# A change to a kernel

A Trainium2 kernel in Tile. Each change is traced through the code before it is run; then its result is given, and at the end why.

## The inputs

From the reference program:

~~~python
kernel_name = 'mk_adaln_d1_jaxref_r2_28e614'
~~~

The reference program's inputs, by name, type and shape:

~~~text
L0_attn_u: float32 [4, 1024, 2048]
L0_attn_Lambda_ri: float32 [64, 2]
L0_attn_p_ri: float32 [64, 2]
L0_attn_q_ri: float32 [64, 2]
L0_attn_Vc_ri: float32 [64, 64, 2]
L0_attn_Ct_ri: float32 [1, 64, 2]
L0_attn_Bp: float32 [64, 1]
L0_attn_D: float32 [1]
L0_attn_log_step: float32 [1]
L0_ffn_W: float32 [2048, 2048]
L0_ffn_bias: float32 [2048]
L0_ffn_A: float32 [16, 16, 2048]
L0_ffn_Bf: float32 [16, 2048, 16]
L0_ffn_coeffs: float32 [16]
L0_ffn_scales: float32 [16]
L0_c: float32 [4, 2048]
L0_wmod: float32 [2048, 12288]
~~~

## The kernel

This version passes the check below.

~~~python
from contextlib import ExitStack
import numpy as np
import concourse.bass as bass
import concourse.tile as tile
from concourse import mybir, bass_isa
from concourse.bass import ds
from concourse.masks import make_identity
from concourse._compat import with_exitstack
F32 = mybir.dt.float32
F16 = mybir.dt.float16
I32 = mybir.dt.int32
AF = mybir.ActivationFunctionType
ALU = mybir.AluOpType
AX = mybir.AxisListType
MUL, ADD, SUB = ALU.mult, ALU.add, ALU.subtract
PSUM = bass.MemoryType.PSUM
DRAM = bass.MemoryType.DRAM
RED = bass_isa.ReduceOp
P = 128
D = 2048
NB = 4
NC = D // P
HC = NC // 2
NU = 16
LNMAX = 46.0
FP_TOP = 4096.0
class Net:
    def __init__(self, ctx, tc, io):
        self.ctx, self.tc, self.nc, self.io = ctx, tc, tc.nc, io
        self.cst = ctx.enter_context(tc.tile_pool(name="cst", bufs=1))
        self.dram = ctx.enter_context(tc.tile_pool(name="scr", bufs=1, space=DRAM))
        self.acc = ctx.enter_context(tc.tile_pool(name="acc", bufs=5, space=PSUM))
        self.tps = ctx.enter_context(tc.tile_pool(name="tps", bufs=2, space=PSUM))
        self.mps = ctx.enter_context(tc.tile_pool(name="mps", bufs=1, space=PSUM))
    def const(self, name, shape, dt=F32):
        return self.cst.tile(shape, dt, tag=name, name=name)
    def pow2(self, pool, m, n, name, top=FP_TOP):
        v = self.nc.vector
        s = pool.tile([P, n], F32, tag=name + "_s", name=name + "_s")
        inv = pool.tile([P, n], F32, tag=name + "_i", name=name + "_i")
        v.tensor_scalar(inv, m, 1e-30, None, ALU.max)
        v.tensor_scalar(inv.bitcast(I32), inv.bitcast(I32), 0x7F800000, None, ALU.bitwise_and)
        v.tensor_scalar(inv, inv, 1.0 / top, None, MUL)
        v.reciprocal(s, inv)
        return s, inv
    def allmax(self, pool, m, n, name):
        r = pool.tile([P, n], F32, tag=name + "_r", name=name + "_r")
        self.nc.gpsimd.partition_all_reduce(r, m, P, RED.absmax)
        return r
    def rstd(self, pool, var, out, n, name):
        v = self.nc.vector
        ve = pool.tile([P, n], F32, tag=name + "_v", name=name + "_v")
        t = pool.tile([P, n], F32, tag=name + "_t", name=name + "_t")
        v.tensor_scalar(ve, var, 1e-5, None, ADD)
        self.nc.scalar.activation(t, ve, AF.Sqrt)
        v.reciprocal(out, t)
        v.tensor_tensor(t, out, out, MUL)
        v.tensor_tensor(t, t, ve, MUL)
        v.tensor_scalar(t, t, -0.5, 1.5, MUL, ADD)
        v.tensor_tensor(out, out, t, MUL)
    def s4(self, pool):
        nc, io = self.nc, self.io
        v = nc.vector
        tt, tsc, stt = v.tensor_tensor, v.tensor_scalar, v.scalar_tensor_tensor
        def T(shape, name, dt=F32):
            return pool.tile(shape, dt, tag=name, name=name)
        vec = T([P, 4, 2], "s4vec")
        vc = T([P, 64, 2], "s4vc")
        for h in range(2):
            hp = slice(64 * h, 64 * h + 64)
            nc.scalar.dma_start(out=vec[hp, 0, :], in_=io["Lambda_ri"])
            nc.scalar.dma_start(out=vec[hp, 1, :], in_=io["p_ri"])
            nc.scalar.dma_start(out=vec[hp, 2, :], in_=io["q_ri"])
            nc.scalar.dma_start(out=vec[hp, 3, :], in_=io["Ct_ri"].rearrange("o n c -> (o n) c"))
            nc.scalar.dma_start(out=vc[hp], in_=io["Vc_ri"])
        bp = T([P, 64], "s4bp")
        nc.sync.dma_start(out=bp, in_=io["Bp"].rearrange("m o -> (m o)").partition_broadcast(P))
        ls = T([P, 1], "s4ls")
        nc.sync.dma_start(out=ls, in_=io["log_step"].partition_broadcast(P))
        cs = T([P, 2, D], "s4cs")
        nc.sync.dma_start(out=cs, in_=io["t_cs"].partition_broadcast(P))
        csk = T([P, 2, 16], "s4csk")
        nc.sync.dma_start(out=csk, in_=io["t_csk"])
        tw = T([P, 2, 16, 16], "s4tw")
        nc.sync.dma_start(out=tw, in_=io["t_tw"])
        dft = T([P, 2, P], "s4dft")
        nc.sync.dma_start(out=dft, in_=io["t_dft"])
        z = T([P, 4], "s4z")
        mag = 12582912.0
        tsc(z[:, 0:1], ls, -1.4426950408889634, mag, MUL, ADD)
        tsc(z[:, 0:1], z[:, 0:1], mag, None, SUB)
        stt(z[:, 1:2], z[:, 0:1], -0.693359375, ls, MUL, SUB)
        stt(z[:, 1:2], z[:, 0:1], 2.12194440e-4, z[:, 1:2], MUL, ADD)
        co = [1 / 5040, 1 / 720, 1 / 120, 1 / 24, 1 / 6, 0.5, 1.0, 1.0]
        tsc(z[:, 2:3], z[:, 1:2], co[0], co[1], MUL, ADD)
        for c in co[2:]:
            tsc(z[:, 2:3], z[:, 2:3], z[:, 1:2], c, MUL, ADD)
        tsc(z[:, 3:4], z[:, 0:1], 128.0, 8388608.0, ADD, MUL)
        zi = T([P, 1], "s4zi", I32)
        v.tensor_copy(zi, z[:, 3:4])
        ts2 = T([P, 1], "s4ts")
        tt(ts2, z[:, 2:3], zi.bitcast(F32), MUL)
        vb = T([P, 2, 64], "s4vb")
        bq = T([P, 2], "s4bq")
        for c in range(2):
            tt(vb[:, c, :], vc[:, :, c], bp, MUL)
        v.tensor_reduce(bq, vb, AX.X, ADD)
        coef = T([P, 8], "s4coef")
        t8 = T([P, 8], "s4t8")
        lo, hi = slice(0, 64), slice(64, 128)
        lam, pv, qv, ct = (vec[:, i, :] for i in range(4))
        for i, (x, y) in enumerate(((ct, bq), (ct, pv), (qv, bq), (qv, pv))):
            re, im = t8[:, 2 * i : 2 * i + 1], t8[:, 2 * i + 1 : 2 * i + 2]
            tt(re, x[:, 0:1], y[:, 0:1], MUL)
            stt(re, x[:, 1:2], y[:, 1:2], re, MUL, ADD)
            tt(im, x[:, 1:2], y[:, 0:1], MUL)
            stt(im, x[:, 0:1], y[:, 1:2], im, MUL, SUB)
        t8v = t8.rearrange("p (v c) -> p v c", c=2)
        cov = coef.rearrange("p (v c) -> p v c", c=2)
        v.tensor_copy(coef[lo], t8[lo])
        tsc(cov[hi, :, 0], t8v[hi, :, 1], -1.0, None, MUL)
        v.tensor_copy(cov[hi, :, 1], t8v[hi, :, 0])
        nl = T([P, 2], "s4nl")
        tsc(nl, lam, -1.0, None, MUL)
        fa = T([P, 2], "s4fa")
        v.tensor_copy(fa[lo, 0:1], nl[lo, 0:1])
        v.tensor_copy(fa[hi, 0:1], lam[hi, 1:2])
        v.memset(fa[lo, 1:2], 0.0)
        tsc(fa[hi, 1:2], ts2[hi], -1.0, None, MUL)
        rp = self.mps.tile([P, 16, 8], F32, tag="m", name="s4rp")
        w = 512
        for c0 in range(0, D, w):
            cc, sc = cs[:, 0, ds(c0, w)], cs[:, 1, ds(c0, w)]
            wi = pool.tile([P, w], F32, tag="s4wi", name="s4wi", bufs=2)
            wr = pool.tile([P, w], F32, tag="s4wr", name="s4wr", bufs=2)
            nu = pool.tile([P, w], F32, tag="s4nu", name="s4nu", bufs=2)
            tsc(wi, sc, ts2, None, MUL)
            stt(wi, cc, nl[:, 1:2], wi, MUL, ADD)
            nc.scalar.activation(wr, cc, AF.Square, scale=nl[:, 0:1])
            tsc(nu, sc, fa[:, 1:2], None, MUL)
            stt(nu, cc, fa[:, 0:1], nu, MUL, ADD)
            nc.scalar.activation(wi, wi, AF.Square)
            tt(wr, wr, wi, ADD)
            v.reciprocal(wr, wr)
            tt(nu, nu, wr, MUL)
            for c in range(w // P):
                g = c0 // P + c
                nc.tensor.matmul(
                    rp[:, g, :], nu[:, ds(P * c, P)], coef,
                    start=(g == 0), stop=(g == NC - 1), skip_group_check=True,
                )
        r = T([P, 8, 16], "s4R")
        v.tensor_copy(r.rearrange("p v k -> p k v"), rp)
        ck, sk = csk[:, 0, :], csk[:, 1, :]
        n16 = [0]
        def new():
            n16[0] += 1
            return T([P, 16], f"s4q{n16[0]}")
        def cmul(xr, xi, yr, yi, conj=False):
            zr, zm, t, u = new(), new(), new(), new()
            tt(zr, xr, yr, MUL)
            tt(t, xi, yi, MUL)
            tt(zr, zr, t, ADD if conj else SUB)
            tt(zm, xi, yr, MUL)
            tt(u, xr, yi, MUL)
            tt(zm, zm, u, SUB if conj else ADD)
            return zr, zm
        mr, mi = cmul(r[:, 2], r[:, 3], r[:, 4], r[:, 5])
        dr, di, d2, t = new(), new(), new(), new()
        tt(dr, ck, r[:, 6], MUL)
        tsc(dr, dr, 1.0, None, ADD)
        tt(di, ck, r[:, 7], MUL)
        tt(d2, dr, dr, MUL)
        tt(t, di, di, MUL)
        tt(d2, d2, t, ADD)
        v.reciprocal(d2, d2)
        tt(d2, d2, ck, MUL)
        qr, qi = cmul(mr, mi, dr, di, conj=True)
        tt(qr, qr, d2, MUL)
        tt(qi, qi, d2, MUL)
        tt(qr, r[:, 0], qr, SUB)
        tt(qi, r[:, 1], qi, SUB)
        ar, ai = cmul(ck, sk, qr, qi)
        def bc(x):
            return x.unsqueeze(1).to_broadcast([P, 16, 16])
        zz = T([P, 2, 16], "s4zz")
        w1, w2 = T([P, 16, 16], "s4w1"), T([P, 16, 16], "s4w2")
        for o, (x, y, op) in enumerate(((ar, ai, SUB), (ai, ar, ADD))):
            tt(w1, tw[:, 0], bc(x), MUL)
            tt(w2, tw[:, 1], bc(y), MUL)
            tt(w1, w1, w2, op)
            v.tensor_reduce(zz[:, o, :], w1, AX.X, ADD)
        kp = self.mps.tile([P, 16], F32, tag="m", name="s4kp")
        for c in range(2):
            nc.tensor.matmul(kp, dft[:, c, :], zz[:, c, :], start=(c == 0), stop=(c == 1))
        return kp
    def toeplitz(self, pool):
        nc, v = self.nc, self.nc.vector
        kk = pool.tile([P, 16], F32, tag="kk", name="kk")
        kp = self.s4(pool)
        v.tensor_copy(kk, kp)
        dt = pool.tile([1, 1], F32, tag="dt", name="dt")
        nc.sync.dma_start(out=dt, in_=self.io["D"].unsqueeze(0))
        v.tensor_tensor(kk[0:1, 0:1], kk[0:1, 0:1], dt, ADD)
        m = pool.tile([P, 1], F32, tag="km", name="km")
        v.tensor_reduce(m, kk, AX.X, ALU.max, apply_absolute_value=True)
        s, self.kinv = self.pow2(self.cst, self.allmax(pool, m, 1, "km"), 1, "ks")
        v.tensor_scalar(kk, kk, s, None, MUL)
        kd = self.dram.tile([P + D], F32, tag="kd", name="kd")
        z = pool.tile([1, P], F32, tag="kz", name="kz")
        v.memset(z, 0.0)
        nc.sync.dma_start(out=kd[0:P].unsqueeze(0), in_=z)
        nc.sync.dma_start(out=kd[P:].rearrange("(a b) -> a b", b=16), in_=kk)
        rows = self.dram.tile([P * (P + D)], F32, tag="kr", name="kr")
        nc.sync.dma_start(out=rows.rearrange("(s n) -> s n", s=P), in_=kd.partition_broadcast(P))
        kb = pool.tile([P, D], F32, tag="kb", name="kb")
        src = bass.AP(tensor=rows.tensor, offset=rows.offset + P, ap=[[P + D - 1, P], [1, D]])
        nc.sync.dma_start(out=kb, in_=src)
        kv = kb.rearrange("p (m e t) -> p m e t", e=2, t=P)
        ev, od = kv[:, :, 0, :], kv[:, :, 1, :]
        self.kf = []
        for f in range(3):
            hi = self.kpool.tile([P, HC * P], F16, tag=f"kh{f}", name=f"kh{f}")
            lo = self.kpool.tile([P, HC * P], F16, tag=f"kl{f}", name=f"kl{f}")
            h3, l3 = (x.rearrange("p (m t) -> p m t", t=P) for x in (hi, lo))
            if f == 0:
                src = ev
            else:
                src = pool.tile([P, HC, P], F32, tag="kdif", name="kdif")
                if f == 1:
                    v.tensor_scalar(src[:, 0:1], ev[:, 0:1], -1.0, None, MUL)
                    v.tensor_tensor(src[:, 1:], od[:, 0 : HC - 1], ev[:, 1:], SUB)
                else:
                    v.tensor_tensor(src, od, ev, SUB)
            v.tensor_copy(h3, src)
            v.tensor_tensor(l3, src, h3, SUB)
            self.kf.append((hi, lo))
    def prep_mod(self, pool):
        nc, v = self.nc, self.nc.vector
        c = pool.tile([P, NB, 16], F32, tag="mc", name="mc")
        nc.sync.dma_start(out=c, in_=self.io["c"].rearrange("b (p j) -> p b j", j=16))
        th = pool.tile([P, NB, 16], F32, tag="mth", name="mth")
        nc.scalar.activation(th, c, AF.Tanh, scale=0.5)
        v.tensor_scalar(th, th, 0.5, 0.5, MUL, ADD)
        v.tensor_tensor(th, th, c, MUL)
        self.sct = self.const("sct", [P, 16, 8, NB])
        v.tensor_copy(
            self.sct.rearrange("p j r b -> p r b j"),
            th.unsqueeze(1).to_broadcast([P, 8, NB, 16]),
        )
    def mod_begin(self):
        self.modps = self.mps.tile([P, 512], F32, tag="m", name="modps")
    def mod_load(self, pool, sec, j):
        w = pool.tile([P, D], F32, tag="wm", name="wm")
        src = self.io["wmod"].rearrange("(p j) n -> p j n", j=16)
        self.nc.sync.dma_start(out=w, in_=src[:, j, ds(sec * D, D)])
        return w
    def mod_mm(self, w, j):
        for g in range(4):
            self.nc.tensor.matmul(
                self.modps[32 * g : 32 * g + 32, :],
                self.sct[:, j].rearrange("p r b -> p (r b)"),
                w[:, ds(512 * g, 512)],
                start=(j == 0), stop=(j == 15), skip_group_check=True,
            )
    def mod_column(self, pool, name, plus_one):
        nc, v = self.nc, self.nc.vector
        row = pool.tile([P, 512], F32, tag="mg0", name="mrow")
        nc.scalar.copy(row, self.modps)
        ps = self.tps.tile([P, 4, P], F32, tag="t", name="mtp")
        for c in range(4):
            nc.tensor.transpose(ps[:, c, :], row[:, ds(P * c, P)], self.ident)
        col = self.const(name, [P, NC, NB])
        src = ps.rearrange("p c (q r) -> p q c r", r=32)[:, :, :, 0:NB]
        dst = col.rearrange("p (q c) b -> p q c b", c=4)
        v.tensor_scalar(dst, src, plus_one, None, ADD)
        return col
    def mod_gate(self, pool, name, bias=None):
        nc, v = self.nc, self.nc.vector
        g = pool.tile([P, 512], F32, tag="mg0", name="mg0")
        v.tensor_copy(g, self.modps)
        m = pool.tile([P, 512], F32, tag="mg1", name="mg1")
        nc.scalar.activation(m, g, AF.Abs)
        v.tensor_scalar(m, m, 0.25, None, ALU.max)
        v.tensor_scalar(g, g, 0.0, 2.0, ALU.is_ge, MUL)
        v.scalar_tensor_tensor(g, g, 1.0, m, SUB, MUL)
        outs = [g]
        if bias is not None:
            bt = pool.tile([P, 512], F32, tag="mg2", name="mg2")
            for q in range(4):
                nc.sync.dma_start(out=bt[32 * q : 32 * q + 32], in_=bias[ds(512 * q, 512)].partition_broadcast(32))
            v.tensor_tensor(bt, bt, g, MUL)
            outs.append(bt)
        res = []
        for i, t in enumerate(outs):
            dr = self.dram.tile([NB, D], F32, tag=f"{name}{i}", name=f"{name}{i}")
            for q in range(4):
                nc.sync.dma_start(out=dr[:, ds(512 * q, 512)], in_=t[32 * q : 32 * q + NB])
            res.append(dr)
        return res
    def fold_scale(self, pool, mul, add, name, winv=None):
        v = self.nc.vector
        if winv is not None:
            for t in (mul, add):
                v.tensor_tensor(t, t, winv.unsqueeze(2).to_broadcast([P, NC, NB]), MUL)
        b = pool.tile([P, 2, NB], F32, tag="fsb", name="fsb")
        for i, t in enumerate((mul, add)):
            v.tensor_reduce(b[:, i, :], t.rearrange("p c b -> p b c"), AX.X, ALU.max, apply_absolute_value=True)
        m = pool.tile([P, NB], F32, tag="fsm", name="fsm")
        v.scalar_tensor_tensor(m, b[:, 0, :], LNMAX, b[:, 1, :], MUL, ADD)
        s, inv = self.pow2(self.cst, self.allmax(pool, m, NB, name), NB, name)
        for t in (mul, add):
            v.tensor_tensor(t, t, s.unsqueeze(1).to_broadcast([P, NC, NB]), MUL)
        return inv
    def prep_lora(self, pool, tmp):
        nc, v, io = self.nc, self.nc.vector, self.io
        ws = pool.tile([P, 2, 2], F32, tag="lws", name="lws")
        for i, n in enumerate(("coeffs", "scales")):
            x = io[n]
            for k in range(2):
                src = bass.AP(tensor=x.tensor, offset=x.offset + 8 * k, ap=[[1, 8], [0, 16], [1, 1]])
                nc.sync.dma_start(out=ws[:, i, k : k + 1], in_=src)
        a = tmp.tile([P, 2, D], F32, tag="we", name="la")
        nc.sync.dma_start(out=a, in_=io["A"].rearrange("e r d -> (e r) d").rearrange("(k p) d -> p k d", p=P))
        am = pool.tile([P, 2], F32, tag="lam", name="lam")
        v.tensor_reduce(am, a, AX.X, ALU.max, apply_absolute_value=True)
        sa, ia = self.pow2(pool, am, 2, "lsa")
        wt = pool.tile([P, 2], F32, tag="lwt", name="lwt")
        v.tensor_tensor(wt, ws[:, 0, :], ws[:, 1, :], MUL)
        v.tensor_tensor(wt, wt, ia, MUL)
        self.lad = self.dram.tile([HC, P, 2, 2, 2, P], F16, tag="lad", name="lad")
        for k in range(2):
            v.tensor_scalar(a[:, k], a[:, k], sa[:, k : k + 1], None, MUL)
            for h in range(2):
                hl = tmp.tile([P, 2, 1024], F16, tag="wch", name="lah", bufs=2)
                ah = a[:, k, ds(1024 * h, 1024)]
                nc.scalar.copy(hl[:, 0], ah)
                v.tensor_tensor(hl[:, 1], ah, hl[:, 0], SUB)
                for x in range(2):
                    nc.sync.dma_start(
                        out=self.lad[:, :, k, x, h].rearrange("c p d -> p c d"),
                        in_=hl[:, x].rearrange("p (c d) -> p c d", d=P),
                    )
        b = tmp.tile([P, 2, D], F32, tag="we", name="lb")
        nc.sync.dma_start(out=b, in_=io["BfT"].rearrange("(k p) o -> p k o", p=P))
        for k in range(2):
            v.tensor_scalar(b[:, k], b[:, k], wt[:, k : k + 1], None, MUL)
        bm = pool.tile([P, 1], F32, tag="lbm", name="lbm")
        v.tensor_reduce(bm, b, AX.XY, ALU.max, apply_absolute_value=True)
        sb, self.linv = self.pow2(self.cst, self.allmax(pool, bm, 1, "lbm"), 1, "lsb")
        self.bh = pool.tile([P, 2, D], F16, tag="lbh", name="lbh")
        self.bl = pool.tile([P, 2, D], F16, tag="lbl", name="lbl")
        for k in range(2):
            v.tensor_scalar(b[:, k], b[:, k], sb, None, MUL)
            nc.scalar.copy(self.bh[:, k], b[:, k])
            v.tensor_tensor(self.bl[:, k], b[:, k], self.bh[:, k], SUB)
        self.winv = self.const("winv", [P, NC])
        self.wcd = self.dram.tile([2, 7, P, HC, 2, 512], F16, tag="wcd", name="wcd")
    def merge(self, pool, tmp, c):
        nc, v = self.nc, self.nc.vector
        la = tmp.tile([P, 2, 2, 2, P], F16, tag="lac", name="lac")
        nc.sync.dma_start(out=la, in_=self.lad[c])
        we = tmp.tile([P, 2, D], F32, tag="we", name="we")
        for h in range(2):
            nc.sync.dma_start(out=we[:, h], in_=self.io["WT"][ds(P * (c + HC * h), P), :])
        for h in range(2):
            for q in range(4):
                ps = self.acc.tile([P, 512], F32, tag="a", name="lps")
                osl = ds(512 * q, 512)
                n = 0
                for k in range(2):
                    for x, y in ((0, self.bh), (0, self.bl), (1, self.bh)):
                        nc.tensor.matmul(ps, la[:, k, x, h], y[:, k, osl], start=(n == 0), stop=(n == 5))
                        n += 1
                v.scalar_tensor_tensor(we[:, h, osl], ps, self.linv, we[:, h, osl], MUL, ADD)
                yield
        m = pool.tile([P, 1], F32, tag="wem", name="wem")
        v.tensor_reduce(m, we, AX.XY, ALU.max, apply_absolute_value=True)
        s, inv = self.pow2(pool, m, 1, "wes")
        for h in range(2):
            v.tensor_copy(self.winv[:, c + HC * h : c + HC * h + 1], inv)
            nc.scalar.activation(we[:, h], we[:, h], AF.Copy, scale=s)
        yield
        b11, b12 = we[:, 0, 0:1024], we[:, 0, 1024:2048]
        b21, b22 = we[:, 1, 0:1024], we[:, 1, 1024:2048]
        combos = ((b11, b22, ADD), (b11,), (b12, b22, SUB), (b21, b11, SUB), (b22,), (b11, b12, ADD), (b21, b22, ADD))
        for i, cb in enumerate(combos):
            if len(cb) == 1:
                t = cb[0]
            else:
                t = tmp.tile([P, 1024], F32, tag="wct", name="wct")
                nc.gpsimd.tensor_tensor(t, cb[0], cb[1], cb[2])
            hl = tmp.tile([P, 2, 2, 512], F16, tag="wch", name="wch", bufs=2)
            tv = t.rearrange("p (q n) -> p q n", n=512)
            nc.scalar.copy(hl[:, :, 0, :], tv)
            v.tensor_tensor(hl[:, :, 1, :], tv, hl[:, :, 0, :], SUB)
            nc.sync.dma_start(out=self.wcd[:, i, :, c].rearrange("q p h n -> p q h n"), in_=hl)
            yield
    def normalize(self, pl, x, tag):
        nc, v = self.nc, self.nc.vector
        st = pl["sm"].tile([P, 4, 6], F32, tag="st" + tag, name="st" + tag)
        for q in range(4):
            v.bn_stats(st[:, q], x[:, ds(512 * q, 512)])
        mv = pl["sm"].tile([P, 2], F32, tag="mv" + tag, name="mv" + tag)
        v.bn_aggr(mv, st)
        rs = pl["sm"].tile([P, 1], F32, tag="rs" + tag, name="rs" + tag)
        self.rstd(pl["sm"], mv[:, 1:2], rs, 1, "r" + tag)
        n = pl["n"].tile([P, D], F32, tag="n", name="n" + tag)
        v.tensor_scalar(n, x, mv[:, 0:1], rs, SUB, MUL)
        return n
    def conv_load(self, pl, r):
        x = pl["x"].tile([P, D], F32, tag="x", name="x")
        self.nc.sync.dma_start(out=x, in_=self.io["x"][ds(P * r, P), :])
        return x
    def conv_prep(self, pl, r, x):
        nc, v = self.nc, self.nc.vector
        b = r // 8
        n = self.normalize(pl, x, "1")
        hs = [[pl["h"].tile([P, HC, P], F16, tag=f"h{f}{x}", name=f"h{f}{x}") for x in range(2)] for f in range(3)]
        for c0 in range(0, NC, 4):
            tp = self.tps.tile([P, 4, P], F32, tag="t", name="tp")
            t = pl["t"].tile([P, 4, P], F32, tag="t", name="t")
            for k in range(4):
                c = c0 + k
                nc.tensor.transpose(tp[:, k], n[:, ds(P * c, P)], self.ident)
                nc.scalar.activation(
                    t[:, k], tp[:, k], AF.Identity,
                    bias=self.sa[:, c, b : b + 1], scale=self.ca[:, c, b : b + 1],
                )
            tv = t.rearrange("p (i e) n -> p i e n", e=2)
            sm = pl["t"].tile([P, 2, P], F32, tag="sm", name="sm")
            v.tensor_tensor(sm, tv[:, :, 0, :], tv[:, :, 1, :], ADD)
            for f, src in enumerate((sm, tv[:, :, 1, :], tv[:, :, 0, :])):
                hi, lo = (x[:, c0 // 2 : c0 // 2 + 2] for x in hs[f])
                nc.scalar.copy(hi, src)
                v.tensor_tensor(lo, src, hi, SUB)
        return hs
    def conv_mm(self, pl, hs):
        nc, v = self.nc, self.nc.vector
        y = pl["y"].tile([P, D], F32, tag="y", name="y")
        yv = y.rearrange("p (j e t) -> p j e t", e=2, t=P)
        for q in range(2):
            last = 4 * q + 3
            for f in range(3):
                ps = self.acc.tile([P, 4, P], F32, tag="a", name=f"y{f}")
                pf = ps.rearrange("p j t -> p (j t)")
                for i in range(last + 1):
                    o = P * max(0, i - 4 * q)
                    k0 = P * max(0, 4 * q - i)
                    n = 512 - o
                    n3 = 0
                    for x, z in ((0, 0), (0, 1), (1, 0)):
                        nc.tensor.matmul(
                            pf[:, o:512], hs[f][x][:, i], self.kf[f][z][:, ds(k0, n)],
                            start=(i == 0 and n3 == 0), stop=(i == last and n3 == 2),
                        )
                        n3 += 1
                if f == 0:
                    qs = pl["t"].tile([P, 4, P], F32, tag="qs", name="qs")
                    nc.scalar.copy(qs, ps)
                else:
                    v.tensor_tensor(yv[:, 4 * q : 4 * q + 4, f - 1, :], ps, qs, ADD)
        return y
    def conv_post(self, pl, r, x, y):
        nc, v = self.nc, self.nc.vector
        v.tensor_tensor(y, y, self.gat, MUL)
        v.tensor_tensor(y, y, x, ADD)
        nc.sync.dma_start(out=self.x1d[r], in_=y)
        n = self.normalize(pl, y, "2")
        for c0 in range(0, NC, 4):
            nt = pl["nt"].tile([P, 4, P], F32, tag="nt", name="nt")
            tp = self.tps.tile([P, 4, P], F32, tag="t", name="tp2")
            for k in range(4):
                nc.tensor.transpose(tp[:, k], n[:, ds(P * (c0 + k), P)], self.ident)
            nc.scalar.copy(nt, tp)
            nc.sync.dma_start(out=self.n2d[r // 2][:, c0 : c0 + 4, r % 2, :], in_=nt)
    def gate_tile(self, pool, dr, b, inv, tag, cols=None):
        t = pool.tile([P, D], F32, tag=tag, name=tag)
        self.nc.sync.dma_start(out=t, in_=dr[b].partition_broadcast(P))
        for s in inv:
            self.nc.vector.tensor_scalar(t, t, s, None, MUL)
        return t
    def left(self, pl, u):
        nc, v = self.nc, self.nc.vector
        b = u // 4
        t = pl["t"].tile([P, NC, 2, P], F32, tag="t", name="gt")
        for q in range(4):
            for h in range(2):
                sl = slice(HC * h + 2 * q, HC * h + 2 * q + 2)
                nc.sync.dma_start(out=t[:, sl], in_=self.n2d[u][:, sl])
                for c in range(sl.start, sl.stop):
                    nc.scalar.activation(
                        t[:, c], t[:, c], AF.Identity,
                        bias=self.sb[:, c, b : b + 1], scale=self.cb[:, c, b : b + 1],
                    )
        a11, a12 = t[:, 0:HC, 0, :], t[:, HC:NC, 0, :]
        a21, a22 = t[:, 0:HC, 1, :], t[:, HC:NC, 1, :]
        combos = {
            0: (a11, a22, ADD), 2: (a11,), 1: (a21, a22, ADD), 4: (a11, a12, ADD),
            3: (a22,), 6: (a12, a22, SUB), 5: (a21, a11, SUB),
        }
        res = {}
        for i, cb in combos.items():
            hl = pl["l"].tile([P, HC, 2, P], F16, tag="l", name="lf")
            if len(cb) == 1:
                s = cb[0]
            else:
                s = pl["s"].tile([P, HC, P], F32, tag="s", name="ls")
                v.tensor_tensor(s, cb[0], cb[1], cb[2])
            nc.scalar.copy(hl[:, :, 0, :], s)
            v.tensor_tensor(hl[:, :, 1, :], s, hl[:, :, 0, :], SUB)
            nc.sync.dma_start(out=self.lfd[u, i], in_=hl)
            res[i] = hl
        return res
    def left_load(self, pl, u, i):
        hl = pl["l"].tile([P, HC, 2, P], F16, tag="l", name="lf")
        self.nc.sync.dma_start(out=hl, in_=self.lfd[u, i])
        return hl
    def left_again(self, pl, u):
        return {i: self.left_load(pl, u, i) for i in ORDER}
    def ffn_unit(self, pl, u, q, lf, wc):
        nc, v = self.nc, self.nc.vector
        ps = {}
        def prod(i, name):
            first = name not in ps
            if first:
                ps[name] = self.acc.tile([P, 512], F32, tag="a", name="f" + name)
            n = 0
            for k in range(HC):
                for x, y in ((0, 0), (0, 1), (1, 0)):
                    nc.tensor.matmul(
                        ps[name], lf[i][:, k, x, :], wc[i][:, k, y, :],
                        start=(first and n == 0), stop=(n == 3 * HC - 1), skip_group_check=True,
                    )
                    n += 1
        def copy(name, tag):
            t = pl["e"].tile([P, 512], F32, tag=tag, name=tag)
            nc.scalar.copy(t, ps[name])
            return t
        xs = []
        for r in range(2):
            x = pl["o"].tile([P, 2, 512], F32, tag="o", name="xo")
            src = self.x1d[2 * u + r].rearrange("p (h n) -> p h n", h=2)[:, :, ds(512 * q, 512)]
            nc.sync.dma_start(out=x, in_=src)
            v.tensor_tensor(x, x, self.gbias, ADD)
            xs.append(x)
        def finish(r, h, cv):
            t = pl["e"].tile([P, 512], F32, tag="fin", name="fin")
            v.tensor_tensor(t, cv, self.gbt[:, h], MUL)
            v.tensor_tensor(xs[r][:, h], xs[r][:, h], t, ADD)
        prod(0, "X")
        s1 = copy("X", "s1")
        prod(2, "Y")
        s3 = copy("Y", "s3")
        prod(1, "Z")
        s2 = copy("Z", "s2")
        v.tensor_tensor(s3, s3, s2, SUB)
        v.tensor_tensor(s1, s1, s3, ADD)
        prod(4, "Y")
        c12 = copy("Y", "c12")
        finish(0, 1, c12)
        prod(3, "Z")
        c21 = copy("Z", "c21")
        finish(1, 0, c21)
        v.tensor_tensor(s3, s3, c12, SUB)
        v.tensor_tensor(s3, s3, c21, ADD)
        prod(6, "X")
        v.tensor_tensor(s3, s3, ps["X"], ADD)
        finish(0, 0, s3)
        prod(5, "V")
        v.tensor_tensor(s1, s1, ps["V"], ADD)
        finish(1, 1, s1)
        for r in range(2):
            dst = self.io["out"][ds(256 * u + P * r, P), :].rearrange("p (h n) -> p h n", h=2)[:, :, ds(512 * q, 512)]
            nc.sync.dma_start(out=dst, in_=xs[r])
ORDER = (0, 2, 1, 4, 3, 6, 5)
STEPS = 7
@with_exitstack
def net(ctx: ExitStack, tc: tile.TileContext, io):
    nc = tc.nc
    k = Net(ctx, tc, io)
    k.ident = k.const("ident", [P, P])
    make_identity(nc, k.ident)
    k.x1d = k.dram.tile([32, P, D], F32, tag="x1d", name="x1d")
    k.n2d = k.dram.tile([NU, P, NC, 2, P], F32, tag="n2d", name="n2d")
    k.lfd = k.dram.tile([NU, 7, P, HC, 2, P], F16, tag="lfd", name="lfd")
    with tc.tile_pool(name="wm", bufs=3) as wmp, tc.tile_pool(name="msm", bufs=1) as msm, \
            tc.tile_pool(name="kt", bufs=1) as k.kpool:
        k.prep_mod(msm)
        with tc.tile_pool(name="st", bufs=1) as stp:
            k.toeplitz(stp)
        def section(sec):
            for q in range(16):
                if q == 0:
                    k.mod_begin()
                k.mod_mm(k.mod_load(wmp, sec, q), q)
                yield
            if sec == 0:
                k.sa = k.mod_column(msm, "sa", 0.0)
                k.hinv = k.fold_scale(msm, k.ca, k.sa, "fs1")
            elif sec == 1:
                k.ca = k.mod_column(msm, "ca", 1.0)
            elif sec == 2:
                k.gad, = k.mod_gate(msm, "gad")
            elif sec == 4:
                k.cb = k.mod_column(msm, "cb", 1.0)
            elif sec == 3:
                k.sb = k.mod_column(msm, "sb", 0.0)
            else:
                k.gbd = k.mod_gate(msm, "gbd", io["bias"])
            yield
        for sec in (1, 0):
            for _ in section(sec):
                pass
        pools = {}
        with ExitStack() as p1:
            for name, bufs in (("lora", 1), ("mrg", 1), ("x", 4), ("n", 2), ("h", 2), ("t", 2), ("y", 2), ("sm", 4), ("g", 1), ("nt", 2)):
                pools[name] = p1.enter_context(tc.tile_pool(name="p1" + name, bufs=bufs, reuse_waits="tile"))
            pl = pools
            def rest():
                yield from section(2)
                k.prep_lora(pl["lora"], pl["mrg"])
                yield
                for c in range(HC):
                    yield from k.merge(pl["lora"], pl["mrg"], c)
                for sec in (4, 3, 5):
                    yield from section(sec)
                k.ginv = k.fold_scale(msm, k.cb, k.sb, "fs2", k.winv)
                yield
            fill = rest()
            xs, hs = {}, {}
            for r in range(2):
                xs[r] = k.conv_load(pl, r)
            hs[0] = k.conv_prep(pl, 0, xs[0])
            for _ in range(18):
                next(fill)
            for r in range(32):
                if r + 2 < 32:
                    xs[r + 2] = k.conv_load(pl, r + 2)
                if r + 1 < 32:
                    hs[r + 1] = k.conv_prep(pl, r + 1, xs[r + 1])
                b = r // 8
                if r % 8 == 0:
                    k.gat = k.gate_tile(pl["g"], k.gad, b, [k.hinv[:, b : b + 1], k.kinv], "gat")
                y = k.conv_mm(pl, hs.pop(r))
                k.conv_post(pl, r, xs.pop(r), y)
                for _ in range(STEPS):
                    next(fill, None)
            for _ in fill:
                pass
    with ExitStack() as p2:
        pl = {}
        for name, bufs in (("w", 1), ("t", 1), ("s", 1), ("l", 8), ("o", 3), ("e", 1), ("g", 1)):
            pl[name] = p2.enter_context(tc.tile_pool(name="p2" + name, bufs=bufs, reuse_waits="tile"))
        for q in range(2):
            lf, wc = {}, {}
            make = k.left if q == 0 else k.left_again
            if q == 0:
                lf[0] = make(pl, 0)
            else:
                lf[0] = {}
            for i in ORDER:
                w = pl["w"].tile([P, HC, 2, 512], F16, tag=f"w{i}", name=f"w{i}")
                nc.sync.dma_start(out=w, in_=k.wcd[q, i])
                wc[i] = w
                if q == 1:
                    lf[0][i] = k.left_load(pl, 0, i)
            for u in range(NU):
                b = u // 4
                if u % 4 == 0:
                    ts_ = []
                    for i in range(2):
                        t = pl["g"].tile([P, 2, 512], F32, tag=f"gb{i}", name=f"gb{i}")
                        src = k.gbd[i][b].rearrange("(h n) -> h n", h=2)[:, ds(512 * q, 512)]
                        nc.sync.dma_start(out=t, in_=src.partition_broadcast(P))
                        ts_.append(t)
                    k.gbt, k.gbias = ts_
                    nc.vector.tensor_scalar(k.gbt, k.gbt, k.ginv[:, b : b + 1], None, MUL)
                k.ffn_unit(pl, u, q, lf.pop(u), wc)
                if u + 1 < NU:
                    lf[u + 1] = make(pl, u + 1)
def tables():
    n = D
    kv = np.arange(n)
    cs = np.stack([np.cos(np.pi * kv / n), np.sin(np.pi * kv / n)]).astype(np.float32)
    k1 = np.arange(P)[:, None]
    kk = k1 + P * np.arange(16)[None]
    csk = np.stack([np.cos(np.pi * kk / n), np.sin(np.pi * kk / n)], 1).astype(np.float32)
    ph = 2 * np.pi * (kk[:, None, :] * np.arange(16)[None, :, None] % n) / n
    tw = np.stack([np.cos(ph), np.sin(ph)], 1).astype(np.float32)
    a = 2 * np.pi * ((k1 * np.arange(P)[None]) % P) / P
    dft = (np.stack([np.cos(a), -np.sin(a)], 1) / n).astype(np.float32)
    return dict(t_cs=cs, t_csk=csk, t_tw=tw, t_dft=dft)
def layout(inputs):
    g = {n.removeprefix("L0_attn_").removeprefix("L0_ffn_").removeprefix("L0_"): np.asarray(a) for n, a in inputs.items()}
    r = {n: g[n] for n in ("Lambda_ri", "p_ri", "q_ri", "Vc_ri", "Ct_ri", "Bp", "D", "log_step", "bias", "A", "coeffs", "scales", "c", "wmod")}
    r["x"] = g["u"].reshape(-1, D)
    r["WT"] = g["W"].T
    r["BfT"] = g["Bf"].transpose(0, 2, 1).reshape(-1, D)
    r.update(tables())
    return {n: np.ascontiguousarray(a) for n, a in r.items()}
def kernel(**inputs):
    import concourse.bacc as _bacc
    from concourse.bass_utils import run_bass_kernel_spmd as _run
    nc = _bacc.Bacc("TRN2", target_bir_lowering=False, num_devices=1)
    arrays, io = {}, {}
    for name, a in layout(inputs).items():
        arrays[f"in_{name}"] = a
        io[name] = nc.dram_tensor(f"in_{name}", a.shape, mybir.dt.from_np(a.dtype), kind="ExternalInput").ap()
    io["out"] = nc.dram_tensor("out_0", (NB * 1024, D), F32, kind="ExternalOutput").ap()
    with tile.TileContext(nc) as tc:
        net(tc, io)
    r = _run(nc, [arrays], core_ids=[0])
    return r.results[0]["out_0"].reshape(NB, 1024, D)
~~~

## The check

Each version is built for the chip and then run in the instruction-level simulator with its race detector on. The run must end, and the outputs must be finite and agree with the reference within bounds. A version can fail by a data race, a semaphore race, a deadlock, NaN or inf, wrong values, a read of memory that it has not written, or a refusal by the build. The simulator fills memory that was never written with NaN and refuses most reads of bytes that still belong to an earlier tile. Tile gives a tile its slot at its first write; tiles of one tag take their slots in the order in which the code first writes them, while other ready work may be reordered; a deadlock over slots is found when the kernel is built.

## Change 1, to the kernel above

~~~diff
--- before.py
+++ after.py
@@ -38,7 +38,7 @@
         v = self.nc.vector
         s = pool.tile([P, n], F32, tag=name + "_s", name=name + "_s")
         inv = pool.tile([P, n], F32, tag=name + "_i", name=name + "_i")
-        v.tensor_scalar(inv, m, 1e-30, None, ALU.max)
+        v.tensor_scalar(inv, m, 1e-18, None, ALU.max)
         v.tensor_scalar(inv.bitcast(I32), inv.bitcast(I32), 0x7F800000, None, ALU.bitwise_and)
         v.tensor_scalar(inv, inv, 1.0 / top, None, MUL)
         v.reciprocal(s, inv)
@@ -127,7 +127,7 @@
         v.tensor_copy(fa[hi, 0:1], lam[hi, 1:2])
         v.memset(fa[lo, 1:2], 0.0)
         tsc(fa[hi, 1:2], ts2[hi], -1.0, None, MUL)
-        rp = self.mps.tile([P, 16, 8], F32, tag="m", name="s4rp")
+        rp = self.tps.tile([P, 16, 8], F32, tag="t", name="s4rp")
         w = 512
         for c0 in range(0, D, w):
             cc, sc = cs[:, 0, ds(c0, w)], cs[:, 1, ds(c0, w)]
@@ -190,14 +190,18 @@
             tt(w2, tw[:, 1], bc(y), MUL)
             tt(w1, w1, w2, op)
             v.tensor_reduce(zz[:, o, :], w1, AX.X, ADD)
-        kp = self.mps.tile([P, 16], F32, tag="m", name="s4kp")
+        kp = self.tps.tile([P, 16], F32, tag="t", name="s4kp")
         for c in range(2):
             nc.tensor.matmul(kp, dft[:, c, :], zz[:, c, :], start=(c == 0), stop=(c == 1))
         return kp
-    def toeplitz(self, pool):
+    def toeplitz(self, pool, others):
         nc, v = self.nc, self.nc.vector
         kk = pool.tile([P, 16], F32, tag="kk", name="kk")
-        kp = self.s4(pool)
+        with self.tc.high_priority():
+            kp = self.s4(pool)
+        for o in others:
+            for _ in o:
+                pass
         v.tensor_copy(kk, kp)
         dt = pool.tile([1, 1], F32, tag="dt", name="dt")
         nc.sync.dma_start(out=dt, in_=self.io["D"].unsqueeze(0))
@@ -321,26 +325,15 @@
                 src = bass.AP(tensor=x.tensor, offset=x.offset + 8 * k, ap=[[1, 8], [0, 16], [1, 1]])
                 nc.sync.dma_start(out=ws[:, i, k : k + 1], in_=src)
         a = tmp.tile([P, 2, D], F32, tag="we", name="la")
-        nc.sync.dma_start(out=a, in_=io["A"].rearrange("e r d -> (e r) d").rearrange("(k p) d -> p k d", p=P))
+        nc.sync.dma_start(out=a, in_=io["A"].rearrange("c p k h d -> p c k (h d)"))
         am = pool.tile([P, 2], F32, tag="lam", name="lam")
-        v.tensor_reduce(am, a, AX.X, ALU.max, apply_absolute_value=True)
+        av = a.rearrange("p k d -> p (k d)").rearrange("p (c k d) -> p k c d", c=HC, k=2)
+        v.tensor_reduce(am, av, AX.XY, ALU.max, apply_absolute_value=True)
         sa, ia = self.pow2(pool, am, 2, "lsa")
         wt = pool.tile([P, 2], F32, tag="lwt", name="lwt")
         v.tensor_tensor(wt, ws[:, 0, :], ws[:, 1, :], MUL)
         v.tensor_tensor(wt, wt, ia, MUL)
-        self.lad = self.dram.tile([HC, P, 2, 2, 2, P], F16, tag="lad", name="lad")
-        for k in range(2):
-            v.tensor_scalar(a[:, k], a[:, k], sa[:, k : k + 1], None, MUL)
-            for h in range(2):
-                hl = tmp.tile([P, 2, 1024], F16, tag="wch", name="lah", bufs=2)
-                ah = a[:, k, ds(1024 * h, 1024)]
-                nc.scalar.copy(hl[:, 0], ah)
-                v.tensor_tensor(hl[:, 1], ah, hl[:, 0], SUB)
-                for x in range(2):
-                    nc.sync.dma_start(
-                        out=self.lad[:, :, k, x, h].rearrange("c p d -> p c d"),
-                        in_=hl[:, x].rearrange("p (c d) -> p c d", d=P),
-                    )
+        self.lsa = sa
         b = tmp.tile([P, 2, D], F32, tag="we", name="lb")
         nc.sync.dma_start(out=b, in_=io["BfT"].rearrange("(k p) o -> p k o", p=P))
         for k in range(2):
@@ -358,8 +351,13 @@
         self.wcd = self.dram.tile([2, 7, P, HC, 2, 512], F16, tag="wcd", name="wcd")
     def merge(self, pool, tmp, c):
         nc, v = self.nc, self.nc.vector
+        lf = tmp.tile([P, 2, 2, P], F32, tag="laf", name="laf")
+        nc.sync.dma_start(out=lf, in_=self.io["A"][c])
         la = tmp.tile([P, 2, 2, 2, P], F16, tag="lac", name="lac")
-        nc.sync.dma_start(out=la, in_=self.lad[c])
+        for k in range(2):
+            v.tensor_scalar(lf[:, k], lf[:, k], self.lsa[:, k : k + 1], None, MUL)
+        nc.scalar.copy(la[:, 0], lf)
+        v.tensor_tensor(la[:, 1], lf, la[:, 0], SUB)
         we = tmp.tile([P, 2, D], F32, tag="we", name="we")
         for h in range(2):
             nc.sync.dma_start(out=we[:, h], in_=self.io["WT"][ds(P * (c + HC * h), P), :])
@@ -370,32 +368,50 @@
                 n = 0
                 for k in range(2):
                     for x, y in ((0, self.bh), (0, self.bl), (1, self.bh)):
-                        nc.tensor.matmul(ps, la[:, k, x, h], y[:, k, osl], start=(n == 0), stop=(n == 5))
+                        nc.tensor.matmul(ps, la[:, x, k, h], y[:, k, osl], start=(n == 0), stop=(n == 5))
                         n += 1
                 v.scalar_tensor_tensor(we[:, h, osl], ps, self.linv, we[:, h, osl], MUL, ADD)
                 yield
-        m = pool.tile([P, 1], F32, tag="wem", name="wem")
-        v.tensor_reduce(m, we, AX.XY, ALU.max, apply_absolute_value=True)
-        s, inv = self.pow2(pool, m, 1, "wes")
+        m = pool.tile([P, 4], F32, tag="wem", name="wem")
+        for h in range(2):
+            for q in range(2):
+                j = tmp.tile([P, 1024], F32, tag="wct", name="wsq", bufs=2)
+                i = 2 * h + q
+                nc.scalar.activation(j, we[:, h, ds(1024 * q, 1024)], AF.Square, accum_out=m[:, i : i + 1])
+        mm = pool.tile([P, 1], F32, tag="wmm", name="wmm")
+        v.tensor_reduce(mm, m, AX.X, ADD)
+        nc.scalar.activation(mm, mm, AF.Sqrt)
+        s, inv = self.pow2(pool, mm, 1, "wes")
         for h in range(2):
             v.tensor_copy(self.winv[:, c + HC * h : c + HC * h + 1], inv)
             nc.scalar.activation(we[:, h], we[:, h], AF.Copy, scale=s)
         yield
         b11, b12 = we[:, 0, 0:1024], we[:, 0, 1024:2048]
         b21, b22 = we[:, 1, 0:1024], we[:, 1, 1024:2048]
-        combos = ((b11, b22, ADD), (b11,), (b12, b22, SUB), (b21, b11, SUB), (b22,), (b11, b12, ADD), (b21, b22, ADD))
-        for i, cb in enumerate(combos):
-            if len(cb) == 1:
-                t = cb[0]
-            else:
-                t = tmp.tile([P, 1024], F32, tag="wct", name="wct")
-                nc.gpsimd.tensor_tensor(t, cb[0], cb[1], cb[2])
+        def put(i, t):
             hl = tmp.tile([P, 2, 2, 512], F16, tag="wch", name="wch", bufs=2)
             tv = t.rearrange("p (q n) -> p q n", n=512)
             nc.scalar.copy(hl[:, :, 0, :], tv)
             v.tensor_tensor(hl[:, :, 1, :], tv, hl[:, :, 0, :], SUB)
             nc.sync.dma_start(out=self.wcd[:, i, :, c].rearrange("q p h n -> p q h n"), in_=hl)
-            yield
+        def comb(x, y, op):
+            t = tmp.tile([P, 1024], F32, tag="wct", name="wct", bufs=2)
+            WENG(nc).tensor_tensor(t, x, y, op)
+            return t
+        put(0, b11)
+        put(1, b21)
+        yield
+        put(2, b22)
+        t3 = comb(b22, b12, SUB)
+        put(6, t3)
+        yield
+        t2 = comb(t3, b11, ADD)
+        put(5, t2)
+        yield
+        put(3, comb(b21, t2, SUB))
+        yield
+        put(4, comb(b12, b11, SUB))
+        yield
     def normalize(self, pl, x, tag):
         nc, v = self.nc, self.nc.vector
         st = pl["sm"].tile([P, 4, 6], F32, tag="st" + tag, name="st" + tag)
@@ -406,7 +422,12 @@
         rs = pl["sm"].tile([P, 1], F32, tag="rs" + tag, name="rs" + tag)
         self.rstd(pl["sm"], mv[:, 1:2], rs, 1, "r" + tag)
         n = pl["n"].tile([P, D], F32, tag="n", name="n" + tag)
-        v.tensor_scalar(n, x, mv[:, 0:1], rs, SUB, MUL)
+        if tag in ACTNORM:
+            mb = pl["sm"].tile([P, 1], F32, tag="mb" + tag, name="mb" + tag)
+            v.scalar_tensor_tensor(mb, mv[:, 0:1], -1.0, rs, MUL, MUL)
+            nc.scalar.activation(n, x, AF.Identity, bias=mb, scale=rs)
+        else:
+            v.tensor_scalar(n, x, mv[:, 0:1], rs, SUB, MUL)
         return n
     def conv_load(self, pl, r):
         x = pl["x"].tile([P, D], F32, tag="x", name="x")
@@ -416,13 +437,15 @@
         nc, v = self.nc, self.nc.vector
         b = r // 8
         n = self.normalize(pl, x, "1")
-        hs = [[pl["h"].tile([P, HC, P], F16, tag=f"h{f}{x}", name=f"h{f}{x}") for x in range(2)] for f in range(3)]
+        hc = [pl["h"].tile([P, NC, P], F16, tag=f"hc{x}", name=f"hc{x}") for x in range(2)]
+        hs = [pl["h"].tile([P, HC, P], F16, tag=f"hs{x}", name=f"hs{x}") for x in range(2)]
         for c0 in range(0, NC, 4):
             tp = self.tps.tile([P, 4, P], F32, tag="t", name="tp")
             t = pl["t"].tile([P, 4, P], F32, tag="t", name="t")
             for k in range(4):
+                nc.tensor.transpose(tp[:, k], n[:, ds(P * (c0 + k), P)], self.ident)
+            for k in range(4):
                 c = c0 + k
-                nc.tensor.transpose(tp[:, k], n[:, ds(P * c, P)], self.ident)
                 nc.scalar.activation(
                     t[:, k], tp[:, k], AF.Identity,
                     bias=self.sa[:, c, b : b + 1], scale=self.ca[:, c, b : b + 1],
@@ -430,36 +453,39 @@
             tv = t.rearrange("p (i e) n -> p i e n", e=2)
             sm = pl["t"].tile([P, 2, P], F32, tag="sm", name="sm")
             v.tensor_tensor(sm, tv[:, :, 0, :], tv[:, :, 1, :], ADD)
-            for f, src in enumerate((sm, tv[:, :, 1, :], tv[:, :, 0, :])):
-                hi, lo = (x[:, c0 // 2 : c0 // 2 + 2] for x in hs[f])
-                nc.scalar.copy(hi, src)
-                v.tensor_tensor(lo, src, hi, SUB)
-        return hs
+            for (hi, lo), src, sl in ((hc, t, slice(c0, c0 + 4)), (hs, sm, slice(c0 // 2, c0 // 2 + 2))):
+                nc.scalar.copy(hi[:, sl], src)
+                v.tensor_tensor(lo[:, sl], src, hi[:, sl], SUB)
+        return hc, hs
     def conv_mm(self, pl, hs):
         nc, v = self.nc, self.nc.vector
+        hc, hs = hs
         y = pl["y"].tile([P, D], F32, tag="y", name="y")
         yv = y.rearrange("p (j e t) -> p j e t", e=2, t=P)
+        def family(ps, f, q, first, stop):
+            pf = ps.rearrange("p j t -> p (j t)")
+            last = 4 * q + 3
+            for i in range(last + 1):
+                o = P * max(0, i - 4 * q)
+                k0 = P * max(0, 4 * q - i)
+                for x, z in ((0, 0), (0, 1), (1, 0)):
+                    h = hs[x][:, i] if f == 0 else hc[x][:, 2 * i + 2 - f]
+                    nc.tensor.matmul(
+                        pf[:, o:512], h, self.kf[f][z][:, ds(k0, 512 - o)],
+                        start=first, stop=(i == last and (x, z) == (1, 0)), skip_group_check=True,
+                    )
+                    first = False
         for q in range(2):
-            last = 4 * q + 3
-            for f in range(3):
-                ps = self.acc.tile([P, 4, P], F32, tag="a", name=f"y{f}")
-                pf = ps.rearrange("p j t -> p (j t)")
-                for i in range(last + 1):
-                    o = P * max(0, i - 4 * q)
-                    k0 = P * max(0, 4 * q - i)
-                    n = 512 - o
-                    n3 = 0
-                    for x, z in ((0, 0), (0, 1), (1, 0)):
-                        nc.tensor.matmul(
-                            pf[:, o:512], hs[f][x][:, i], self.kf[f][z][:, ds(k0, n)],
-                            start=(i == 0 and n3 == 0), stop=(i == last and n3 == 2),
-                        )
-                        n3 += 1
-                if f == 0:
-                    qs = pl["t"].tile([P, 4, P], F32, tag="qs", name="qs")
-                    nc.scalar.copy(qs, ps)
-                else:
-                    v.tensor_tensor(yv[:, 4 * q : 4 * q + 4, f - 1, :], ps, qs, ADD)
+            jj = slice(4 * q, 4 * q + 4)
+            pa = self.acc.tile([P, 4, P], F32, tag="a", name="ya")
+            family(pa, 0, q, True, False)
+            qs = pl["t"].tile([P, 4, P], F32, tag="qs", name="qs")
+            nc.scalar.copy(qs, pa)
+            pb = self.acc.tile([P, 4, P], F32, tag="a", name="yb")
+            family(pb, 2, q, True, True)
+            v.tensor_tensor(yv[:, jj, 1, :], pb, qs, ADD)
+            family(pa, 1, q, False, True)
+            nc.scalar.copy(yv[:, jj, 0, :], pa)
         return y
     def conv_post(self, pl, r, x, y):
         nc, v = self.nc, self.nc.vector
@@ -495,22 +521,26 @@
                     )
         a11, a12 = t[:, 0:HC, 0, :], t[:, HC:NC, 0, :]
         a21, a22 = t[:, 0:HC, 1, :], t[:, HC:NC, 1, :]
-        combos = {
-            0: (a11, a22, ADD), 2: (a11,), 1: (a21, a22, ADD), 4: (a11, a12, ADD),
-            3: (a22,), 6: (a12, a22, SUB), 5: (a21, a11, SUB),
-        }
         res = {}
-        for i, cb in combos.items():
+        def put(i, s):
             hl = pl["l"].tile([P, HC, 2, P], F16, tag="l", name="lf")
-            if len(cb) == 1:
-                s = cb[0]
-            else:
-                s = pl["s"].tile([P, HC, P], F32, tag="s", name="ls")
-                v.tensor_tensor(s, cb[0], cb[1], cb[2])
             nc.scalar.copy(hl[:, :, 0, :], s)
             v.tensor_tensor(hl[:, :, 1, :], s, hl[:, :, 0, :], SUB)
             nc.sync.dma_start(out=self.lfd[u, i], in_=hl)
             res[i] = hl
+        def comb(x, y, op, tag):
+            t = pl["s"].tile([P, HC, P], F32, tag=tag, name=tag)
+            v.tensor_tensor(t, x, y, op)
+            return t
+        put(0, a11)
+        s1 = comb(a21, a22, ADD, "s1")
+        put(4, s1)
+        s2 = comb(s1, a11, SUB, "s2")
+        put(5, s2)
+        put(1, a12)
+        put(6, comb(a11, a21, SUB, "s1"))
+        put(2, comb(a12, s2, SUB, "s1"))
+        put(3, a22)
         return res
     def left_load(self, pl, u, i):
         hl = pl["l"].tile([P, HC, 2, P], F16, tag="l", name="lf")
@@ -549,31 +579,32 @@
             v.tensor_tensor(t, cv, self.gbt[:, h], MUL)
             v.tensor_tensor(xs[r][:, h], xs[r][:, h], t, ADD)
         prod(0, "X")
-        s1 = copy("X", "s1")
+        p1 = copy("X", "p1")
+        prod(4, "Y")
+        p5 = copy("Y", "p5")
+        prod(5, "Z")
+        p6 = copy("Z", "p6")
+        prod(1, "X")
+        finish(0, 0, ps["X"])
+        v.tensor_tensor(p6, p6, p1, ADD)
+        prod(6, "Z")
+        p7 = copy("Z", "p7")
+        v.tensor_tensor(p5, p5, p1, ADD)
+        v.tensor_tensor(p7, p7, p5, ADD)
+        finish(1, 1, p7)
         prod(2, "Y")
-        s3 = copy("Y", "s3")
-        prod(1, "Z")
-        s2 = copy("Z", "s2")
-        v.tensor_tensor(s3, s3, s2, SUB)
-        v.tensor_tensor(s1, s1, s3, ADD)
-        prod(4, "Y")
-        c12 = copy("Y", "c12")
-        finish(0, 1, c12)
+        v.tensor_tensor(p6, p6, ps["Y"], ADD)
+        finish(0, 1, p6)
         prod(3, "Z")
-        c21 = copy("Z", "c21")
-        finish(1, 0, c21)
-        v.tensor_tensor(s3, s3, c12, SUB)
-        v.tensor_tensor(s3, s3, c21, ADD)
-        prod(6, "X")
-        v.tensor_tensor(s3, s3, ps["X"], ADD)
-        finish(0, 0, s3)
-        prod(5, "V")
-        v.tensor_tensor(s1, s1, ps["V"], ADD)
-        finish(1, 1, s1)
+        v.tensor_tensor(p1, p1, ps["Z"], ADD)
+        finish(1, 0, p1)
         for r in range(2):
             dst = self.io["out"][ds(256 * u + P * r, P), :].rearrange("p (h n) -> p h n", h=2)[:, :, ds(512 * q, 512)]
             nc.sync.dma_start(out=dst, in_=xs[r])
-ORDER = (0, 2, 1, 4, 3, 6, 5)
+ORDER = (0, 4, 5, 1, 6, 2, 3)
+ACTNORM = "2"
+def WENG(nc):
+    return nc.vector
 STEPS = 7
 @with_exitstack
 def net(ctx: ExitStack, tc: tile.TileContext, io):
@@ -587,8 +618,6 @@
     with tc.tile_pool(name="wm", bufs=3) as wmp, tc.tile_pool(name="msm", bufs=1) as msm, \
             tc.tile_pool(name="kt", bufs=1) as k.kpool:
         k.prep_mod(msm)
-        with tc.tile_pool(name="st", bufs=1) as stp:
-            k.toeplitz(stp)
         def section(sec):
             for q in range(16):
                 if q == 0:
@@ -609,9 +638,8 @@
             else:
                 k.gbd = k.mod_gate(msm, "gbd", io["bias"])
             yield
-        for sec in (1, 0):
-            for _ in section(sec):
-                pass
+        with tc.tile_pool(name="st", bufs=1) as stp:
+            k.toeplitz(stp, [section(1), section(0)])
         pools = {}
         with ExitStack() as p1:
             for name, bufs in (("lora", 1), ("mrg", 1), ("x", 4), ("n", 2), ("h", 2), ("t", 2), ("y", 2), ("sm", 4), ("g", 1), ("nt", 2)):
@@ -629,15 +657,16 @@
                 yield
             fill = rest()
             xs, hs = {}, {}
+            for r in range(3):
+                xs[r] = k.conv_load(pl, r)
             for r in range(2):
-                xs[r] = k.conv_load(pl, r)
-            hs[0] = k.conv_prep(pl, 0, xs[0])
+                hs[r] = k.conv_prep(pl, r, xs[r])
             for _ in range(18):
                 next(fill)
             for r in range(32):
-                if r + 2 < 32:
-                    xs[r + 2] = k.conv_load(pl, r + 2)
-                if r + 1 < 32:
+                if r + 3 < 32:
+                    xs[r + 3] = k.conv_load(pl, r + 3)
+                if 0 < r < 31:
                     hs[r + 1] = k.conv_prep(pl, r + 1, xs[r + 1])
                 b = r // 8
                 if r % 8 == 0:
@@ -696,6 +725,7 @@
     r = {n: g[n] for n in ("Lambda_ri", "p_ri", "q_ri", "Vc_ri", "Ct_ri", "Bp", "D", "log_step", "bias", "A", "coeffs", "scales", "c", "wmod")}
     r["x"] = g["u"].reshape(-1, D)
     r["WT"] = g["W"].T
+    r["A"] = g["A"].reshape(2, P, 2, HC, P).transpose(3, 1, 0, 2, 4)
     r["BfT"] = g["Bf"].transpose(0, 2, 1).reshape(-1, D)
     r.update(tables())
     return {n: np.ascontiguousarray(a) for n, a in r.items()}
~~~

### Trace

1. The hunks in order.
- `pow2`: floor 1e-30 becomes 1e-18.
- `s4`: `rp` and `kp` move from `mps` tag "m" (1 bank) to `tps` tag "t" (2 banks).
- `toeplitz(pool, others)`: `s4` under `high_priority`, then both mod sections run before `v.tensor_copy(kk, kp)`.
- `prep_lora`: `A` arrives as (c p k h d), `lad` is gone, `self.lsa = sa` is kept.
- `merge`: new tile `laf`, `lac` split there, row norm in place of row max, `wct` now `bufs=2`, Winograd combinations.
- `normalize`: tag "2" goes through ScalarE with `mb`.
- `conv_prep`/`conv_mm`: `hc0/1`, `hs0/1`; family 1 accumulates on `pa`.
- `left`/`ffn_unit`/`ORDER`: Winograd form, tags `s1`, `s2`, `p1`, `p5`, `p6`, `p7`.
- `net`: sections inside the `st` pool, three x tiles ahead, two prepared ahead.
- `layout`: `A` is transposed.

2. `pow2`. The mask keeps 2^e of m, so s = 4096/2^e and a scaled maximum is below 8192. With 1e-18 the scale stays near 4e21, finite. Zero rows give zero. No fault.

3. PSUM. Banks are acc 5 + tps 2 + mps 1 = 8, unchanged. Do `kp` and the two `mtp` tiles block each other on tag "t"? Writes come in the order `rp`, `kp`, `mtp`(sec 1), `mtp`(sec 0). `rp` is released after `v.tensor_copy(r..., rp)`, which `kp` itself depends on, so the first `mtp` takes that bank. The second can take it again after `v.tensor_scalar(dst, src, ...)`, or wait for `v.tensor_copy(kk, kp)`, which depends on no `mtp`. No cycle. `rp` starts only at g == 0 and owns its bank, so columns 8g overwrite on clear bits. `kp` starts with c == 0.

4. Section order. `section(1)` writes `k.ca`; `section(0)` writes `k.sa` and then folds both. The list `[section(1), section(0)]` builds generators, and they run in that order. `k.hinv` is therefore written before `gat`.

5. `A`. Host: rows (2,P) = (k,p), columns (2,HC,P) = (h,c,d); transpose(3,1,0,2,4) gives c,p,k,h,d. The prep DMA writes a [P,2,D] tile from a [P,8,2,256] view: both are 4096 elements per partition. Is the unequal shape refused? `ws[:, i, k : k + 1]` is [128,1] and its source is [8,16,1] in the passing kernel, so an equal count is accepted there. `av` reads the flat order c,k,256 as p k c d and reduces XY to [P,2], which matches the written order. `merge` reads `A[c]` as [P,k,h,d] into `laf`, scales by `lsa[:, k]`, and fills `la[:, x, k, h]`; the matmul index `la[:, x, k, h]` agrees.

6. Row norm. i = 2h+q covers 0..3, so all four columns of `wem` are written before `tensor_reduce`. The norm bounds every element, so |scaled| < 8192. t2 has three terms (< 24576) and b21−t2 four (< 32768), under the fp16 limit 65504. Left side: s2 has three and a12−s2 four terms, the same bounds. No inf.

7. Winograd algebra. Pairs are 0: a11·b11; 1: a12·b21; 2: (a12−s2)·b22; 3: a22·(b21−t2); 4: s1·(b12−b11); 5: s2·t2; 6: (a11−a21)·(b22−b12), with s2 = a21+a22−a11 and t2 = b22−b12+b11. In `ffn_unit`, X = P0+P1 = C11. p7 = (P5+P6)+(P4+P0) = C22. p6 = P5+P0, plus Y = P4+P2, gives C12. p1 = P0 plus Z = P5+P6+P3 gives C21. Signs agree. Later products on one name use start False on set bits and add. `ORDER` (0,4,5,1,6,2,3) matches both the put order and the product order, so the 8 "l" slots release in order.

8. Convolution. Family 0 uses hs = even+odd with kf[0] = ev. Family 2 reads hc[2i] (even) with od−ev, giving odd output. Family 1 reads hc[2i+1] with the shifted difference, giving even output. `pa` is copied to `qs` before family 1 adds with start False. The q = 1 trip runs i = 0..7 with k0 = 512 down to 128 and then 0. The first matmul is full width (o = 0), so the result is right.

9. Prefetch. x: r = 0,1,2 loaded, then r+3 inside; live x tiles at r are r..r+3, four slots. h: hs[0], hs[1] live; at r = 1 hs[2] takes hs[0]'s slot after its matmuls. No cycle.

10. SBUF in p1, where `wm`, `msm`, `kt`, `cst` and all p1 pools are open together. Does growth in `mrg` fit? Bytes per partition:
- wm 3·8192 = 24576; kt 6·2048 = 12288.
- lora `lbh`+`lbl` = 16384.
- mrg: we 16384, wch 2·4096 = 8192, lac 2048, laf 2048, wct 2·4096 = 8192, in all 36864.
- x 4·8192 = 32768; n 16384; h 2·(2·4096+2·2048) = 24576.
- t 2·(2048+1024+2048) = 10240; y 16384; g 8192; nt 4096.
The running sum is 202752.

11. The smaller tiles. msm: mc 256, mth 256, mg0/mg1/mg2 6144, plus four small ones at 32 each, 6784. cst: ident 512, sct 2048, ca/sa/cb/sb 1024, winv 64, eight pow2 tiles 256, 3904. sm: (96+4·32)·2 + 32 for `mb2` = 480, times 4 = 1920. lora small tiles: 11·32 = 352. The total is 202752 + 6784 + 3904 + 1920 + 352 = 215712.

12. The limit. The Trainium skill's SBUF page gives trn2 224 KiB active less 16 KiB of DMA-descriptor scratch: 212992 bytes. The total is 2720 over. Does padding make the difference? Without it, the large part 202752, msm about 6736 and cst about 3728 already give 213216, before sm and the lora scalars. So it does not.

13. Cross-check with the passing version: mrg was 16384+8192+2048+4096 = 30720, 6144 less; h was 6·2048·2 = 24576, equal; `mb2` (128) and one lora scalar (32) were absent. The total was about 209.4 thousand bytes, under 212992. The count is consistent with the old kernel building and the new one not. The 6144 come from `laf` (2048) and from the second `wct` slot (4096).

14. Could a pool be closed by then? `st` is closed, and was not counted. `wm` and `msm` are still needed by sections 2, 4, 3 and 5 inside `rest()`, and `kt` by `conv_mm`; their `with` encloses p1. `lora` and `mrg` stay open through `p1`. Nothing leaves the sum.

15. p2: w 114688, t 16384, s 8192, l 32768, o 12288, e 10240, g 8192 = 202752, plus cst 3904 = 206656, which fits.

16. Weighing. Algebra, ranges, PSUM groups and slot order all close. The p1 pools exceed the partition by about 2.7 KB, which no schedule changes and which the build meets before any run. The remaining doubt is the exact usable size. Forecast: the build refuses for lack of SBUF space.

Verdict before the run: the build refuses it (chance of passing: 14 in 100).

### Result

The version was refused by the build.

~~~text
ValueError: Not enough space for pool "p1nt" with 4 kb per partition, max_allocated=0 in MemoryType.SB. There was 1.1875 kb per partition left
  Pool allocated at kernel.py:646
  line 742, in kernel: net(tc, io)
~~~

## Trying a fix

Steps 10 to 13 found it: "p1nt" asks for 4 kb with 1.1875 kb left, 2880 bytes short against step 12's 2720. A second `wct` slot set it off. Returning its 4096 bytes suffices; dropping `laf`'s 2048 would not. With one slot, the combinations that read an earlier `wct` tile are made in place here.

~~~diff
--- before.py
+++ after.py
@@ -376,5 +376,5 @@
         for h in range(2):
             for q in range(2):
-                j = tmp.tile([P, 1024], F32, tag="wct", name="wsq", bufs=2)
+                j = tmp.tile([P, 1024], F32, tag="wct", name="wsq")
                 i = 2 * h + q
                 nc.scalar.activation(j, we[:, h, ds(1024 * q, 1024)], AF.Square, accum_out=m[:, i : i + 1])
@@ -396,5 +396,5 @@
             nc.sync.dma_start(out=self.wcd[:, i, :, c].rearrange("q p h n -> p q h n"), in_=hl)
         def comb(x, y, op):
-            t = tmp.tile([P, 1024], F32, tag="wct", name="wct", bufs=2)
+            t = tmp.tile([P, 1024], F32, tag="wct", name="wct")
             WENG(nc).tensor_tensor(t, x, y, op)
             return t
@@ -406,8 +406,10 @@
         put(6, t3)
         yield
-        t2 = comb(t3, b11, ADD)
+        t2 = t3
+        WENG(nc).tensor_tensor(t2, t3, b11, ADD)
         put(5, t2)
         yield
-        put(3, comb(b21, t2, SUB))
+        WENG(nc).tensor_tensor(t2, b21, t2, SUB)
+        put(3, t2)
         yield
         put(4, comb(b12, b11, SUB))
~~~

The pool `mrg` shrinks by 4096 bytes, so 5.1875 kb stand before "p1nt" and 1.1875 kb after it. With one slot, a new tile reading the old one would deadlock; both such steps now overwrite `t3` after `put` has read it, and the last `comb` reads only `we`. The second phase fits by step 15. A fault hidden behind the refusal remains possible, in the accumulated squares or the PSUM groups, but the traced algebra closes. Chance of passing: 87 in 100.

The patched version passed the check.

The build accepted the patched version and the check passed; it was not run on a chip. The run confirms that giving back one 4096-byte `wct` slot is enough, but does not prove the other hunks of change 1 one by one. The patch cures the fault. It gives up the overlap of two slots: each update of `t3` waits until `put` has read the old value. No further place needs mending.

## Why change 1 failed

The rule is that pools open together must fit in one SBUF partition at the same time; it comes from the message, and the Trainium skill's SBUF page gives the usable size. Before the change the single `wct` slot protected these lines: each combination was written from `we` alone, so none had to keep an earlier one alive. The absence of `laf` was not needed, since the patched version keeps `laf` and fits.

On a chip. The build refuses this version, so no program exists and nothing reaches a chip.

The trace in hindsight. The forecast was right. Steps 10 to 12 decided it, by summing every pool open together with `p1`; step 13 tied the growth of `mrg` by 6144 bytes to `laf` and the second `wct` slot. The recount gives the same 202752, 215712 and 2720, and 209408 for the old kernel. The refusal bears out step 12's limit to within 160 bytes, a difference that the printed code does not explain, and settles step 16's doubt about whether the pools fit. The patched version keeps the `A` DMA of step 5, the PSUM move of step 3, the prefetch of step 9 and the Winograd products of step 7, and it passed, so the check found no second fault behind the refusal.

To carry over. When a change adds or enlarges a tile, raises `bufs` on a tag, or opens a pool beside others, add the bytes of all pools open at that moment, small padded tiles included, and compare them with 212992 bytes per partition on trn2. Leave a small margin: by the message, the tiles counted here had room for 212832 bytes.
